# A change to a kernel

A Trainium2 kernel in raw Bass. Each change is traced through the code before it is run; then its result is given, and at the end why.

## The inputs

The reference program's inputs, by name, type and shape:

~~~text
L0_attn_x: float32 [2, 4096, 256]
L0_attn_time_mix_r: float32 [1, 1, 256]
L0_attn_time_mix_k: float32 [1, 1, 256]
L0_attn_time_mix_v: float32 [1, 1, 256]
L0_attn_W_r: float32 [256, 256]
L0_attn_W_k: float32 [256, 256]
L0_attn_W_v: float32 [256, 256]
L0_attn_W_o: float32 [256, 256]
L0_attn_time_decay: float32 [16, 16]
L0_attn_time_first: float32 [16, 16]
L0_attn_ln_gamma: float32 [256]
L0_attn_ln_beta: float32 [256]
L0_ffn_wqkv: float32 [2, 256, 1536]
L0_ffn_q_scale: float32 [2, 64]
L0_ffn_k_scale: float32 [2, 64]
L0_ffn_wo: float32 [2, 512, 256]
L0_ffn_ln_g: float32 [2, 256]
L0_ffn_ln_b: float32 [2, 256]
L0_ffn_w1: float32 [2, 256, 1364]
L0_ffn_b1: float32 [2, 1364]
L0_ffn_w2: float32 [2, 682, 256]
L0_ffn_b2: float32 [2, 256]
~~~

## The kernel

This version passes the check below. Parts that the changes do not touch are left out, as marked.

~~~python
from contextlib import ExitStack
import numpy as np
import concourse.bass as bass
from concourse import mybir
F32 = mybir.dt.float32
F32R = mybir.dt.float32r
ALU = mybir.AluOpType
ACT = mybir.ActivationFunctionType
AX_X = mybir.AxisListType.X
NB = 2
T = 4096
NWIN = T // 128
NG = NB * NWIN
C = 256
CH = 256
# ... lines 16 to 21 stand in the diff
EPS_LN = 1e-5
VEC = {"mix_r": 0, "mix_k": 2, "mix_v": 4, "decay": 6, "first": 8, "gamma": 10, "beta": 12,
       "lg": 14, "lb": 18, "b1a": 22, "b1g": 34}
NVEC = 46
class Queues:
    def __init__(self, nc, ctx):
# ... lines 28 to 30 left out
    def op(self, eng, fn, waits=(), sig=None, by=1):
        mark = None
        if sig is not None:
            if sig not in self.sems:
                self.sems[sig] = self.ctx.enter_context(self.nc.semaphore(sig))
                self.count[sig] = 0
            self.count[sig] += by
            mark = (sig, self.count[sig])
        self.q[eng].append((fn, [w for w in waits if w is not None], sig, by))
        return mark
    def run(self, eng, e):
        seen = {}
        for fn, waits, sig, by in self.q[eng]:
            for s, v in waits:
                if seen.get(s, 0) < v:
                    e.wait_ge(self.sems[s], v)
                    seen[s] = v
            if fn is None:
                continue
            ins = fn(e)
            if sig is not None:
                ins.then_inc(self.sems[sig], by)
def build(nc, x, wrkvo, wqkv, wo, w1, w2, b2, vec, qsk, tab, ident_d, grp_d, mask_d, out):
    ctx = ExitStack()
    with ctx:
# ... lines 56 to 60 left out
        def sb(name, shape, c=ctx, dt=F32):
            return c.enter_context(nc.sbuf_tensor(name, [128] + shape, dt))
        def pair(name, shape):
            return [sb(name + p, shape, dt=F32R) for p in "hl"]
        def weight_scratch(name, shape):
            return [nc.dram_tensor(name + p, tuple([128] + shape), F32, kind="Internal").ap() for p in "hl"]
        wq_d = weight_scratch("wq_scratch", [2, 1536])
        wo_d = weight_scratch("wo_scratch", [4, 256])
        w1_d = weight_scratch("w1_scratch", [2, 1386])
        w2_d = weight_scratch("w2_scratch", [6, 256])
# ... lines 71 to 77 stand in the diff
        W2 = pair("W2", [6, 256])
        wdec = sb("wdec", [2])
        wu = sb("wu", [2])
        epsw = sb("epsw", [1])
        mhalf = sb("mhalf", [16])
        gsc = sb("gsc", [NB, 2])
        gsh = sb("gsh", [NB, 2])
        def V(name, i):
            return vecs[:, VEC[name] + i:VEC[name] + i + 1]
# ... lines 87 to 94 stand in the diff
            return op("pool", lambda e: e.tensor_tensor(ap, ap, mhalf[:, 0:w], ALU.pow), [src, MH], sig)
        EPSM = op("dve", lambda e: e.memset(epsw[:, :], EPS_W), [], "cst")
        m = op("act", lambda e: e.activation(wdec[:, :], vecs[:, VEC["decay"]:VEC["decay"] + 2], ACT.Exp),
               [LD0], "wdec_e")
        m = op("dve", lambda e: e.tensor_scalar(wdec[:, :], wdec[:, :], -1.0, None, ALU.mult), [m, LD0], "wdec")
        WU = op("dve", lambda e: e.tensor_tensor(wu[:, :], wdec[:, :], vecs[:, VEC["first"]:VEC["first"] + 2],
                                                 ALU.add), [m], "wdec")
        held = [[] for _ in range(8)]
        turn = [0]
        def bank():
            b = turn[0] % 8
            turn[0] += 1
            free, held[b] = held[b], None
            return b, list(free)
        def before(name, n, *rest):
            return M[(name, n, *rest)] if n >= 0 else None
        with ExitStack() as c1:
            xc = sb("xc", [4, 2, 256], c1)
            mvs = sb("mvs", [2, 2, 6], c1)
# ... lines 114 to 121 stand in the diff
            aS = sb("aS", [2, 2, CH + 1], c1)
            Bc = sb("Bc", [NB, 2], c1)
            q1 = sb("q1", [2, 2, CH], c1)
            km = sb("km", [2, 2, CH], c1)
            BS = sb("BS", [2, 2, CH], c1)
            q2 = sb("q2", [2, CH], c1)
            f = sb("f", [2, 4, 2, CH], c1)
            n2 = sb("n2", [2, 2, CH], c1)
            num = sb("num", [2, 2, CH], c1)
            den = sb("den", [2, 2, CH], c1)
            rw = sb("rw", [2, 2, CH], c1)
            gmv = sb("gmv", [NB, 2, 2], c1)
            gtm = sb("gtm", [NB, 2, 4], c1)
            raw = sb("raw", [2, 768], c1)
            Wc = sb("Wc", [3, 2, 256], c1)
# ... lines 137 to 143 stand in the diff
                for c in range(2):
                    w = op("dve", lambda e, m_=m_, c=c, name=name: e.tensor_scalar(
                        Wc[:, m_, c, :], Wp1[:, m_, c, :], V(name, c), None, ALU.mult), [LDW, LD0], "wmix")
                    WMIX = op("dve", lambda e, m_=m_, c=c: e.tensor_tensor(
                        Wp1[:, m_, c, :], Wp1[:, m_, c, :], Wc[:, m_, c, :], ALU.subtract), [w], "wmix")
            op("dve", lambda e: e.memset(xT[:, :, :, 0:1], 0.0), [], "cst")
            op("dve", lambda e: e.memset(mS[:, :, :, 0:1], LOW), [], "cst")
# ... lines 151 to 156 stand in the diff
            def load_chunk(n):
                b, j = chunks[n]
                M["ldx", n] = dma(xc[:, n % 4, :, :],
                                  x[b, j * CH:(j + 1) * CH, :].rearrange("(w p) c -> p w c", p=128),
                                  [before("xtr", n - 4)], f"ldx{n % 4}")
            def r_stats(n):
# ... lines 163 to 167 left out
                r = op("dve", lambda e: e.tensor_scalar(rsd[:, p, :], mva[:, p, :, 1], EPS_LN, None, ALU.add),
                       [g], "a_rs")
                M["rsd", n] = inv_sqrt(rsd[:, p, :], r, "a_rq")
            def r_norm(n):
                p = n % 2
                for w in range(2):
                    M["xn", n] = op("dve", lambda e, w=w: e.tensor_scalar(
                        xc[:, n % 4, w, :], xc[:, n % 4, w, :], mva[:, p, w, 0:1], rsd[:, p, w:w + 1],
                        ALU.subtract, ALU.mult), [M["rsd", n]], "xn")
            def r_turn(n):
                p = n % 2
                k, free = bank()
                for c in range(2):
                    for w in range(2):
                        M["xtr", n] = op("pe", lambda e, c=c, w=w: e.transpose(
                            PS[:, k, c * 256 + w * 128:c * 256 + (w + 1) * 128],
                            xc[:, n % 4, w, c * 128:(c + 1) * 128], ident[:, :]),
                            [M["xn", n], LD0] + free, "xtr" if (c, w) == (1, 1) else None)
                last = None
                used = before("rkv", n - 2, 1)
                if n >= 2:
                    last = op("act", lambda e: e.activation(xT[:, p, :, 0:1], xT[:, p, :, CH:CH + 1], ACT.Copy),
                              [used, M["xT", n - 2]], "xTc")
                M["xT", n] = op("act", lambda e: e.activation(
                    xT[:, p, :, 1:CH + 1], PS[:, k, :].rearrange("p (c t) -> p c t", c=2), ACT.Copy),
                    [M["xtr", n], last, used, CST], "xT")
# ... lines 194 to 201 stand in the diff
                            for a, W in enumerate((Wp1, Wc)):
                                M["rkv", n, i] = op("pe", lambda e, g=g, c=c, a=a, W=W, k=k, wsel=wsel: e.matmul(
                                    PS[:, k, g * 256:(g + 1) * 256], W[:, wsel, c, g * 128:(g + 1) * 128],
                                    xT[:, p, c, a:a + CH], start=(c + a == 0), stop=(c + a == 2)),
                                    [M["xT", n], WMIX] + free, "rkv" if (g, c, a) == (1, 1, 1) else None)
                    ws = [M["rkv", n, i], before(last, n - R)] + ([before("evv", n - R)] if i == 1 else [])
                    M["ev", n, i] = op("act", lambda e, k=k, dst=dst, fn=fn, R=R: e.activation(
                        dst[:, n % R, :, :], PS[:, k, :].rearrange("p (g t) -> p g t", g=2), fn), ws, "ev")
                    held[k] = [M["ev", n, i]]
            def r_carry_max(n):
                if n >= 2:
                    M["msc0", n] = op("pool", lambda e: e.tensor_copy(mS[:, n % 4, :, 0:1],
                                                                      mS[:, (n - 2) % 4, :, CH:CH + 1]),
                                      [M["msc", n - 2], before("q1", n - 4)], "msc0")
            def r_carry_acc(n):
                p = n % 2
                if n >= 2:
                    M["asc0", n] = op("pool", lambda e: e.tensor_copy(aS[:, p, :, 0:1], aS[:, p, :, CH:CH + 1]),
                                      [M["asc", n - 2], M["n1", n - 2]], "asc0")
            def r_max(n):
                s, p = n % 4, n % 2
# ... lines 223 to 235 stand in the diff
                p = n % 2
                M["ec", n] = op("act", lambda e: e.activation(q1[:, p, :, :], q1[:, p, :, :], ACT.Exp),
                                [M["q1", n]], "ec")
                M["ed", n] = op("act", lambda e: e.activation(km[:, p, :, :], km[:, p, :, :], ACT.Exp),
                                [M["km", n]], "ed")
            def r_sum(n):
                b, p = chunks[n][0], n % 2
                for g in range(2):
                    M["bsc", n] = op("dve", lambda e, g=g: e.tensor_tensor_scan(
                        BS[:, p, g, :], q1[:, p, g, :], km[:, p, g, :], Bc[:, b, g:g + 1], ALU.mult, ALU.add),
                        [M["ec", n], M["ed", n], before("Bc", n - 2), before("bS", n - 2), CST], "bsc")
                M["Bc", n] = op("dve", lambda e: e.tensor_copy(Bc[:, b, :], BS[:, p, :, CH - 1]), [M["bsc", n]], "Bc")
            def r_log(n):
# ... lines 249 to 252 left out
                if n >= 2:
                    c = op("pool", lambda e: e.tensor_copy(bS[:, s, :, 0:1], bS[:, (n - 2) % 3, :, CH:CH + 1]),
                           [M["bS", n - 2], before("q2", n - 3)], "bSc")
                M["bS", n] = op("pool", lambda e: e.tensor_tensor(bS[:, s, :, 1:CH + 1], mS[:, n % 4, :, 1:CH + 1],
                                                                  BS[:, p, :, :], ALU.add),
                                [M["lB", n], c, before("q2", n - 3), CST], "bS")
            def r_q(n):
# ... lines 260 to 266 stand in the diff
                    M["f", n, i] = op("dve", lambda e, i=i, o=o: e.tensor_scalar(f[:, p, i, :, :], q2[:, :, :], 0.0,
                                                                                 None, o), used, "f")
                for i, o in ((3, ALU.max), (2, ALU.min)):
                    for g in range(2):
                        M["f", n, i] = op("dve", lambda e, i=i, g=g, o=o: e.tensor_scalar(
                            f[:, p, i, g, :], q2[:, g, :], wu[:, g:g + 1], 0.0, ALU.subtract, o), used, "f")
            def r_exps(n):
                p = n % 2
                for i, sc_ in ((1, -1.0), (3, -1.0), (0, 1.0), (2, 1.0)):
# ... lines 276 to 283 stand in the diff
                c = M.get(("asc0", n))
                for g in range(2):
                    M["asc", n] = op("dve", lambda e, g=g: e.tensor_tensor_scan(
                        aS[:, p, g, 1:CH + 1], f[:, p, 0, g, :], f[:, p, 1, g, :], aS[:, p, g, 0:1], ALU.mult, ALU.add),
                        [M["xe", n, 0], M["evv", n], c, CST], "asc")
                M["dn", n] = op("dve", lambda e: e.scalar_tensor_tensor(
                    out=den[:, p, :, :], in0=f[:, p, 2, :, :], scalar=epsw[:, 0:1], in1=f[:, p, 3, :, :],
                    op0=ALU.add, op1=ALU.add), [M["xe", n, 2], M["xe", n, 3], EPSM, before("rw", n - 2)], "dn")
                M["n1", n] = op("dve", lambda e: e.tensor_tensor(num[:, p, :, :], f[:, p, 2, :, :], aS[:, p, :, 0:CH],
                                                                 ALU.mult),
                                [M["xe", n, 2], M["asc", n], before("rw", n - 2)], "n1")
# ... lines 295 to 302 left out
            def r_gate(n):
                p = n % 2
                M["num", n] = op("pool", lambda e: e.tensor_tensor(num[:, p, :, :], num[:, p, :, :], n2[:, p, :, :],
                                                                   ALU.add), [M["n1", n], M["n2", n]], "num")
                M["ns", n] = op("pool", lambda e: e.tensor_tensor(num[:, p, :, :], num[:, p, :, :], sg[:, n % 8, :, :],
                                                                  ALU.mult), [M["num", n], M["ev", n, 2]], "ns")
            def r_out(n):
                b, j = chunks[n]
                p = n % 2
                M["rw", n] = op("dve", lambda e: e.tensor_tensor(rw[:, p, :, :], num[:, p, :, :], den[:, p, :, :],
                                                                 ALU.mult),
                                [M["ns", n], M["rd", n], before("str", n - 2), before("bst", n - 2)], "rw")
# ... lines 315 to 317 left out
                M["str", n] = dma(rwkv_d[b, :, :, j * CH:(j + 1) * CH].rearrange("g p t -> p g t"), rw[:, p, :, :],
                                  [M["rw", n]], f"str{p}")
            def weight_pieces(l):
                w = w1[l].rearrange("(k p) n -> p k n", p=128)
                A, tl = slice(0, 128), slice(0, TAIL)
                ps = [(WQ, lambda t, k=k, o=o: t[:, k, o:o + 768], A, 768,
                       [(A, 0, 768, wqkv[l, k * 128:(k + 1) * 128, o:o + 768], 0)])
                      for k in range(2) for o in (0, 768)]
                ps += [(WO, lambda t, k=k: t[:, k:k + 2, :].rearrange("p k n -> p (k n)"), A, 512,
                        [(A, 0, 512, wo[l, k * 128:(k + 2) * 128, :].rearrange("(k p) n -> p k n", p=128), 2)])
                       for k in (0, 2)]
                for k in range(2):
                    ps.append((W1, lambda t, k=k: t[:, k, 0:640], A, 640, [(A, 0, 640, w[:, k, 0:640], 0)]))
                    ps.append((W1, lambda t, k=k: t[:, k, 640:1386], A, 746,
                               [(A, 0, 640, w[:, k, HID:HID + 640], 0), (A, 640, TAIL, w[:, k, 640:HID], 0),
                                (A, 704, TAIL, w[:, k, HID + 640:2 * HID], 0)]))
                ps += [(W2, lambda t, k=k, m=m: t[:, k:k + m, :].rearrange("p k n -> p (k n)"), A, m * 256,
                        [(A, 0, m * 256, w2[l, k * 128:(k + m) * 128, :].rearrange("(k p) n -> p k n", p=128), m)])
                       for k, m in ((0, 3), (3, 2))]
                ps.append((W2, lambda t: t[0:TAIL + 1, 5, :], slice(0, TAIL + 1), 256,
                           [(tl, 0, 256, w2[l, 640:HID, :], 0), (slice(TAIL, TAIL + 1), 0, 256, b2[l:l + 1, :], 0)]))
# ... lines 339 to 341 left out
            def load_piece(i):
                l, (tiles, view, rows, n, parts) = todo[i]
                used = SPLIT[i - 2] if i >= 2 else None
                zero = None
                if n == 746:
                    zero = op("pool", lambda e: e.memset(raw[:, i % 2, 640 + TAIL:704], 0.0), [used], "w_z")
                for r, c, w, src, k in parts:
                    dst = raw[r, i % 2, c:c + w]
                    m = dma(dst.rearrange("p (k n) -> p k n", k=k) if k else dst, src, [used], f"w_ld{i % 2}")
                LW[i] = [m, zero]
            def split_piece(i):
# ... lines 353 to 359 stand in the diff
                for a in (0, 1):
# ... lines 361 to 367 stand in the diff
                      (2, r_turn), (3, r_rkv), (1, r_norm), (3, r_carry_max), (9, r_carry_acc),
                      (0, r_stats)]
            todo = [(l, p) for l in (1, 0) for p in weight_pieces(l)]
            split_load = {(1 if i < half else 5) + i: i for i in range(2 * half)}
            SPLIT = []
            WST = None
            load_chunk(0)
            load_chunk(1)
            for t in range(N + 13):
# ... lines 377 to 381 left out
                if t - 1 in split_load:
                    split_piece(split_load[t - 1])
                    if len(SPLIT) == half:
# ... lines 385 to 387 left out
            SPLIT_DONE = [SPLIT[-1], WST]
# ... lines 389 to 392 left out
            G1 = op("pe", lambda e: e.matmul(PS[:, 0, 0:4], grp[:, :], gmv[:, :, :, 0].rearrange("p b g -> p (b g)"),
                                             start=True, stop=True), [m, M["xT", N - 1], M["ev", N - 1, 1], LDW], "g1")
            m = op("dve", lambda e: e.tensor_copy(gtm[:, :, :, 0], PS[:, 0, 0:4].rearrange("p (b g) -> p b g", b=2)),
                   [G1], "g2")
            m = op("dve", lambda e: e.tensor_tensor(gtm[:, :, :, 1], gmv[:, :, :, 0], gtm[:, :, :, 0], ALU.subtract),
                   [m], "g2")
            m = op("dve", lambda e: e.tensor_tensor(gtm[:, :, :, 2], gtm[:, :, :, 1], gtm[:, :, :, 1], ALU.mult),
                   [m], "g2")
            m = op("dve", lambda e: e.tensor_tensor(gtm[:, :, :, 3], gtm[:, :, :, 2], gmv[:, :, :, 1], ALU.add),
                   [m], "g2")
            G3 = op("pe", lambda e: e.matmul(PS[:, 1, 0:4], grp[:, :], gtm[:, :, :, 3].rearrange("p b g -> p (b g)"),
                                             start=True, stop=True), [m], "g1")
            m = op("dve", lambda e: e.tensor_scalar(gsc[:, :, :], PS[:, 1, 0:4].rearrange("p (b g) -> p b g", b=2),
                                                    EPS_LN, None, ALU.add), [G3], "g2")
            m = inv_sqrt(gsc[:, :, :].rearrange("p b g -> p (b g)"), m, "g4")
            for b in range(NB):
                m2 = op("dve", lambda e, b=b: e.tensor_tensor(gsc[:, b, :], gsc[:, b, :],
                                                              vecs[:, VEC["gamma"]:VEC["gamma"] + 2], ALU.mult),
                        [m], "g2")
            m = op("dve", lambda e: e.tensor_tensor(gtm[:, :, :, 1], gtm[:, :, :, 0], gsc[:, :, :], ALU.mult),
                   [m2], "g2")
            for b in range(NB):
                GN = op("dve", lambda e, b=b: e.tensor_tensor(gsh[:, b, :], vecs[:, VEC["beta"]:VEC["beta"] + 2],
# ... lines 416 to 427 stand in the diff
        mv0 = sb("mv0", [2])
        r0 = sb("r0", [1])
        y = sb("y", [NY, 256])
        tb = sb("tb", [2, 256])
        rt = sb("rt", [2, 256])
        hT = pair("hT", [2, 129])
# ... lines 434 to 439 left out
        qT = pair("qT", [4, 128])
# ... lines 441 to 443 left out
        kk = sb("kk", [2, 2, 4, 128], dt=F32R)
        vv = sb("vv", [NV, 8, 64])
# ... lines 446 to 449 left out
        PT = sb("PT", [8, 256])
        ro = sb("ro", [8])
        oS = sb("oS", [8, 64])
        oT = pair("oT", [4, 128])
        x2 = sb("x2", [NX, 256])
# ... lines 455 to 458 left out
        z = sb("z", [2, 256])
        zf = sb("zf", [2, 2, 128])
        zT = pair("zT", [2, 256])
        Gl = sb("Gl", [4, 256])
        uT = pair("uT", [6, 256])
        os_ = sb("os", [2, 256])
# ... lines 465 to 471 stand in the diff
        LD2 = dma(qsks[:, :, :], qsk, [END], "ld2")
        M = {}
        def first_win(n):
            return n % NWIN == 0
        def place(n):
            l, g = divmod(n, NG)
            return l, g, g // NWIN, g % NWIN
        def mm3(dst, L, R, start, stop, waits, sig):
            prods = ((0, 0), (1, 0), (0, 1))
            for i, (a, b) in enumerate(prods):
                last = op("pe", lambda e, a=a, b=b, i=i: e.matmul(dst, L(a), R(b), start=start and i == 0,
                                                                  stop=stop and i == 2),
                          waits, sig if i == 2 else None)
            return last
        def high(dst, src, waits, sig):
            return op("act", lambda e: e.activation(dst, src, ACT.Copy), waits, sig)
        def low(dst, src, hi, waits, sig, eng="dve"):
            return op(eng, lambda e: e.tensor_tensor(dst, src, hi.bitcast(F32), ALU.subtract), waits, sig)
        WREADY = {}
        def loads(n):
            l, g, b, w = place(n)
# ... lines 493 to 499 stand in the diff
                M["lxi", n] = dma(xin[:, n % 2, :], x[b, w * 128:(w + 1) * 128, :], [before("x1", n - 2)],
                                  f"lxi{n % 2}")
        def load_y(n):
            l, g, b, w = place(n)
            rows = slice(w * 128, (w + 1) * 128)
            if l:
                M["y", n] = dma(y[:, n % NY, :], y_d[b, rows, :], [M["x2", n - NY], M["sty", g]], f"ly{n % 4}")
        def load_tab(n):
            l, g, b, w = place(n)
            rows = slice(w * 128, (w + 1) * 128)
            M["ltb", n] = dma(tb[:, n % 2, :], tab[rows, :], [before("rt", n - 2)], f"ltb{n % 2}")
        def load_x1(n):
            l, g, b, w = place(n)
            if l:
                M["lx1", n] = dma(x1i[:, n % 2, :], x1_d[b, w * 128:(w + 1) * 128, :],
                                  [M["stx", g], M["os", n - 2] if g >= 2 else None], f"lx1{n % 2}")
        def pre_norm(n):
            l, g, b, w = place(n)
# ... lines 518 to 535 stand in the diff
            held[k] = [a]
            M["stx", n] = dma(x1_d[b, w * 128:(w + 1) * 128, :], x1[:, n % 2, :], [a], f"stx{n % 2}")
            a = op("dve", lambda e: e.bn_stats(st0[:, 0:6], x1[:, n % 2, :]), [a], "ps")
            a = op("dve", lambda e: e.bn_aggr(mv0[:, :], st0[:, 0:6]), [a, before("y0", n - 1)], "ps")
            a = op("dve", lambda e: e.tensor_scalar(r0[:, :], mv0[:, 1:2], EPS_LN, None, ALU.add), [a], "ps")
            M["r0", n] = inv_sqrt(r0[:, :], a, "r0")
        def pre_y(n):
            if n < NG:
                M["y", n] = M["y0", n] = op("dve", lambda e: e.tensor_scalar(
                    y[:, n % NY, :], x1[:, n % 2, :], mv0[:, 0:1], r0[:, 0:1], ALU.subtract, ALU.mult),
                    [M["r0", n], before("x2", n - NY)], "y0")
        def a_rt(n):
            l = n // NG
            M["rt", n] = op("pool", lambda e: e.tensor_tensor(rt[:, n % 2, :], tb[:, n % 2, :], qsks[:, l, :],
                                                              ALU.mult),
                            [M["ltb", n], LD2, before("rope", n - 2, 0)], "rt")
        def a_hT(n):
            k, free = bank()
            for c in range(2):
                t = op("pe", lambda e, c=c: e.transpose(PS[:, k, c * 128:(c + 1) * 128],
                                                        y[:, n % NY, c * 128:(c + 1) * 128], ident[:, :]),
                       [M["y", n]] + free, "p1" if c else None)
            used = before("p2", n - 1, 2)
            if first_win(n):
                c0 = [op("dve", lambda e, a=a: e.memset(hT[a][:, 1, 0:1].bitcast(F32), 0.0), [used], "hTc") for a in (0, 1)]
            else:
                c0 = [op("act", lambda e: e.activation(hT[0][:, 1, 0:1], hT[0][:, 1, 128:129].bitcast(F32), ACT.Copy),
                         [used, M["hTh", n - 1]], "hTa"),
                      op("dve", lambda e: e.tensor_copy(hT[1][:, 1, 0:1], hT[1][:, 1, 128:129].bitcast(F32)),
                         [used, M["hT", n - 1][-1]], "hTc")]
            src = PS[:, k, 0:256].rearrange("p (c t) -> p c t", c=2)
            h = M["hTh", n] = high(hT[0][:, :, 1:129], src, [t, used] + c0, "hTh")
            lo = low(hT[1][:, :, 1:129], src, hT[0][:, :, 1:129], [h] + c0, "hTl")
            held[k] = [lo]
            M["hT", n] = c0 + [h, lo]
        def a_qkv(n, i):
            l = n // NG
            k, free = bank()
            M["qb", n, i] = k
            for c in range(2):
                M["p2", n, i] = mm3(PS[:, k, :], lambda a, c=c: hT[a][:, c, 1 - c:129 - c],
                                    lambda a, c=c: WQ[a][:, c, i * 512:(i + 1) * 512], c == 0, c == 1,
                                    M["hT", n] + free + [WREADY.get(("q", l))], "p2" if c else None)
        def a_square(n, i):
            k = M["qb", n, i]
            M["sq", n, i] = op("act", lambda e: e.activation(sq[:, i * 512:(i + 1) * 512], PS[:, k, :], ACT.Square),
                               [M["p2", n, i], before("ss", n - 1)], "sq")
        def a_rope(n, i):
            k = M["qb", n, i]
            X = PS[:, k, :].rearrange("p (h d) -> p h d", h=8)
            A = Ar[:, i * 512:(i + 1) * 512].rearrange("p (h d) -> p h d", h=8)
# ... lines 587 to 589 left out
            ws = [M["sq", n, i], M["rt", n], before("p3", n - 1, i), before("kr" if i else "qr", n - 1)]
            op("dve", lambda e: e.tensor_tensor(A, X, t0.broadcast_to([128, 8, 64]), ALU.mult), ws)
            op("dve", lambda e: e.tensor_tensor(B[:, :, 0:32], X[:, :, 32:64],
                                                t1[:, :, 0:32].broadcast_to([128, 8, 32]), ALU.mult), ws)
# ... lines 594 to 596 left out
        def a_v(n):
            k = M["qb", n, 2]
            src = PS[:, k, :].rearrange("p (h d) -> p h d", h=8)
            s = n % NV
            used = before("p6", n - NV + 1, 1)
# ... lines 602 to 614 left out
        def a_scale(n):
            M["rs", n] = inv_sqrt(rs[:, n % 2, :], M["rsm", n], "rs")
            A = Ar[:, 512:1024].rearrange("p (h d) -> p h d", h=8)
# ... lines 618 to 622 left out
        def a_qkT(n, i):
            k, free = bank()
# ... lines 625 to 628 left out
            used = [before("p4", n - 1, 1)] + (before("kqd" if i else "qqd", n - 1) or [])
# ... lines 630 to 635 left out
        def a_stack(n, i):
            lo_, hi_ = slice(0, 64), slice(64, 128)
            done = []
            for par, own, other in ((0, lo_, hi_), (1, hi_, lo_)):
                for a, rows in enumerate((own, other)):
                    src = kh if i else qT[a]
                    dst = kk[rows, n % 2, par, :, :] if i else qq[rows, par, :, :]
# ... lines 643 to 648 left out
        def b_scores(n, q):
            c0, c1 = cols(n)
            ks = [bank(), bank()]
            for h in range(4 * q, 4 * q + 4):
                p0 = 64 * (h % 2)
                k, free = ks[h % 2]
                dst = PS[:, k, (h // 2 % 2) * 256 + c0:(h // 2 % 2) * 256 + c1]
                c = h // 2
                side = n % 2 if first_win(n) else slice(0, 2)
                ws = M["kqd", n] + M["qqd", n] + free
# ... lines 659 to 675 left out
        def b_exp(n, q):
            c0, c1 = cols(n)
# ... lines 678 to 681 left out
        def b_turn(n, j):
            c0, c1 = cols(n)
            k, free = bank()
# ... lines 685 to 689 left out
            used = before("p6", n - 1, j // 2)
            src = PS[:, k, :].rearrange("p (h j) -> p h j", h=2)[:, :, c0:c1]
            M["PT", n, j] = high(PT[:, 2 * j:2 * j + 2, c0:c1], src, [M["p5", n, j], used], "pt")
            held[k] = [M["PT", n, j]]
        def b_pv(n, q):
            sides = [n % 2] if first_win(n) else [1 - n % 2, n % 2]
            k, free = bank()
            ws = [M["PT", n, 2 * q], M["PT", n, 2 * q + 1], M["v", n]] + free
# ... lines 698 to 708 left out
            M["on", n, q] = op("dve", lambda e: e.tensor_tensor(
                oS[:, r, :], O, ro[:, r].unsqueeze(2).broadcast_to([128, 4, 64]), ALU.mult),
                [M["p6", n, q], M["ro", n, q], before("p7", n - 1)], "on")
            held[k] = [M["on", n, q]]
        def c_oT(n):
            k, free = bank()
# ... lines 715 to 722 left out
        def c_wo(n):
            l = n // NG
            k, free = bank()
# ... lines 726 to 732 left out
        def c_shift(n):
            s = n % 3
            ws = [M["x2", n], before("z", n - 3)]
            if first_win(n):
                if n:
                    ws.append(op("dve", lambda e: e.memset(h2[0:1, s, :], 0.0), [before("z", n - 3)], "h2z"))
            else:
                dma(h2[0:1, s, :], x2[127:128, (n - 1) % NX, 128:256], ws, f"h2{s}")
            M["h2", n] = dma(h2[1:128, s, :], x2[0:127, n % NX, 128:256], ws, f"h2{s}")
        def c_stats(n):
            a0 = op("dve", lambda e: e.bn_stats(st1[:, 0:6], x2[:, n % NX, 0:128]), [M["x2", n]], "ls")
            a = op("dve", lambda e: e.bn_stats(st1[:, 6:12], h2[:, n % 3, :]), [M["h2", n]], "ls")
            a = op("dve", lambda e: e.bn_aggr(mv1[:, n % 2, :], st1[:, :]), [a0, a, before("z", n - 2)], "ls")
            a = op("dve", lambda e: e.tensor_scalar(r1[:, n % 2, :], mv1[:, n % 2, 1:2], EPS_LN, None, ALU.add), [a], "ls")
            M["r1", n] = inv_sqrt(r1[:, n % 2, :], a, "r1")
        def c_z(n):
            used = before("p10", n - 2)
            op("dve", lambda e: e.tensor_scalar(z[:, n % 2, 0:128], x2[:, n % NX, 0:128], mv1[:, n % 2, 0:1], r1[:, n % 2, 0:1],
                                                ALU.subtract, ALU.mult), [M["r1", n], M["h2", n], used])
            M["z", n] = op("dve", lambda e: e.tensor_scalar(z[:, n % 2, 128:256], h2[:, n % 3, :], mv1[:, n % 2, 0:1], r1[:, n % 2, 0:1],
                                                            ALU.subtract, ALU.mult), [M["r1", n], used], "z")
        def c_zT(n):
            l = n // NG
            k, free = bank()
            for c in range(2):
                M["p10", n] = op("pe", lambda e, c=c: e.transpose(PS[:, k, c * 128:(c + 1) * 128],
                                                                  z[:, n % 2, c * 128:(c + 1) * 128], ident[:, :]),
                                 [M["z", n]] + free, "p10" if c else None)
            for c in range(2):
                m = op("act", lambda e, c=c: e.activation(
                    zf[:, n % 2, c, :], PS[:, k, c * 128:(c + 1) * 128], ACT.Identity, bias=V("lb", 2 * l + c),
                    scale=V("lg", 2 * l + c)), [M["p10", n], before("zT", n - 2)], "zf")
            held[k] = [m]
            used = before("p11", n // 2 - 1, 2)
            half = slice(n % 2 * 128, n % 2 * 128 + 128)
            h = high(zT[0][:, :, half], zf[:, n % 2, :, :], [m, used], "zTh")
            M["zT", n] = low(zT[1][:, :, half], zf[:, n % 2, :, :], zT[0][:, :, half], [h, used], "zTl", "pool")
        def c_mlp(m, part):
# ... lines 771 to 773 left out
            if part < 2:
                j0 = 2 * part
# ... lines 776 to 781 left out
            for k, free, o, wcol, w in prods:
                for c in range(2):
                    done = mm3(PS[0:w, k, o * 256:o * 256 + 256],
                               lambda a, c=c, wcol=wcol, w=w: W1[a][:, c, wcol:wcol + w], lambda a, c=c: zT[a][:, c, :],
                               c == 0, c == 1, [M["zT", 2 * m], M["zT", 2 * m + 1], WREADY.get(("1", l))] + free,
                               "p11" if c else None)
                M["p11", m, part] = done
                if k == kg:
                    gdone = done
            for j in glus:
                lo, hi = (64, 64 + TAIL) if j == 5 else (0, 128)
                o = j % 2 * 256
                bi = vecs[lo:hi, VEC["b1g"] + 6 * l + j:VEC["b1g"] + 6 * l + j + 1]
                M["gl", m, j] = op("act", lambda e, lo=lo, hi=hi, o=o, bi=bi, j=j: e.activation(
                    Gl[lo:hi, j % 4, :], PS[lo:hi, kg, o:o + 256], ACT.Gelu, bias=bi),
                    [gdone, M["u", m, 0] if part == 2 else before("u", m - 1, 2 - part)], "gl")
            for j in glus:
                if j == 5:
                    s, w, gl = PS[0:TAIL, kg, 256:512], TAIL, Gl[64:64 + TAIL, 1, :]
                else:
                    s, w, gl = PS[:, ka, j % 2 * 256:j % 2 * 256 + 256], 128, Gl[:, j % 4, :]
                bi = vecs[0:w, VEC["b1a"] + 6 * l + j:VEC["b1a"] + 6 * l + j + 1]
                M["glu", m, part] = op("dve", lambda e, s=s, w=w, gl=gl, bi=bi, j=j: e.scalar_tensor_tensor(
                    out=Gl[0:w, j % 4, :], in0=s, scalar=bi, in1=gl, op0=ALU.add, op1=ALU.mult),
                    [M["p11", m, part], M["gl", m, j]], "glu")
            held[kg] = [M["glu", m, part], M["gl", m, glus[-1]]]
            held[ka] = [M["glu", m, part]]
# ... lines 809 to 826 stand in the diff
            held[k] = [a]
            rows = slice(w * 128, (w + 1) * 128)
            if l == 0:
                M["sto", n] = M["sty", g] = dma(y_d[b, rows, :], os_[:, n % 2, :], [a], f"sto{n % 2}")
                return
            a = M["os", n] = op("pool", lambda e: e.tensor_tensor(os_[:, n % 2, :], os_[:, n % 2, :],
                                                                  x1i[:, n % 2, :], ALU.add),
                                [a, M["lx1", n]], "os")
            M["sto", n] = dma(out[b, rows, :], os_[:, n % 2, :], [a], f"sto{n % 2}")
        def reload(key, pairs, last):
            for dst, src in pairs:
                WREADY[key, 1] = dma(dst.bitcast(F32), src, [last, SPLIT_DONE[-1]], "w_re" + key)
        def at_switch(fn):
            return lambda n: fn(n) if n == NG - 1 else None
        re_q = at_switch(lambda n: reload("q", [(WQ[a][:, :, :], wq_d[a]) for a in (0, 1)], M["p2", n, 2]))
# ... lines 842 to 848 stand in the diff
            return lambda n, *rest: stage(n, *rest) if n % 2 == odd else None
        ORDER = [
            (0, pre_norm), (1, pre_y),
            (10, c_z), (9, c_stats), (3, a_scale),
            (8, c_wo), (8, re_o), (8, c_shift), (7, c_oT), (5, b_exp, 1), (11, parity(c_zT, 1)), (6, b_pv, 0),
            (12, pairs(c_mlp, None), 0), (13, pairs(c_w2, 0)),
# ... lines 855 to 911 left out
def kernel(**inputs):
# ... lines 913 to 919 left out
    vec = _np.zeros((128, NVEC), _np.float32)
# ... lines 921 to 935 left out
    wrkvo = _np.stack([a["L0_attn_W_" + n].T for n in "rkvo"])
# ... lines 937 to 948 left out
~~~

## The check

Each version is built for the chip and then run in the instruction-level simulator with its race detector on. The run must end, and the outputs must be finite and agree with the reference within bounds. A version can fail by a data race, a semaphore race, a deadlock, NaN or inf, wrong values, a read of memory that it has not written, or a refusal by the build. The simulator fills memory that was never written with NaN and refuses most reads of bytes that still belong to an earlier tile. The race detector takes semaphore waits and drains, with what follows from them, as order. Queue order serves between TensorE's matmuls and transposes, except in the row-tile case below; on another engine it does not order a compute instruction's write after an earlier compute instruction's read, whatever the distance. It also counts as data races, when nothing orders them, two engines on one PSUM bank and 32-partition quadrant, reads included; two matmuls from different row tiles of one tiling mode into one bank and quadrant; and two Pool instructions in which different Q7 cores both read or both write the same 16 partitions, the cores being counted from each operand's start partition. A wait on an engine's compute instruction covers its earlier compute instructions. Most reads of SBUF or PSUM bytes last written under another tensor's name are refused, padding included.

## Change 1, to the kernel above

~~~diff
--- before.py
+++ after.py
@@ -16,6 +16,7 @@
 NCH = T // CH
 HID = 682
 TAIL = HID - 5 * 128
+STK = 64 + TAIL + 1
 LOW = -1.0e38
 MASKED = -1.0e30
 EPS_W = 1e-8
@@ -71,7 +72,7 @@
         PS = ctx.enter_context(nc.psum_tensor("ps", [128, 8, 512], F32))
         ident = sb("ident", [128])
         vecs = sb("vecs", [NVEC])
-        Wp = sb("Wp", [2, 256])
+        Wp = pair("Wp", [2, 256])
         WQ = pair("WQ", [2, 1536])
         WO = pair("WO", [4, 256])
         W1 = pair("W1", [2, 1386])
@@ -87,8 +88,7 @@
         def dma(dst, src, waits, sig):
             return op("sp", lambda e: e.dma_start(dst, src), waits, sig, 16)
         dma(ident[:, :], ident_d, [], "ld0")
-        dma(vecs[:, :], vec, [], "ld0")
-        LD0 = dma(Wp[:, :, :], wrkvo[3].rearrange("(k p) n -> p k n", p=128), [], "ld0")
+        LD0 = dma(vecs[:, :], vec, [], "ld0")
         MH = op("pool", lambda e: e.memset(mhalf[:, :], -0.5), [], "mh")
         def inv_sqrt(ap, src, sig):
             w = ap.shape[-1]
@@ -114,8 +114,8 @@
             mva = sb("mva", [2, 2, 2], c1)
             rsd = sb("rsd", [2, 2], c1)
             xT = sb("xT", [2, 2, CH + 1], c1)
-            kS = sb("kS", [6, 2, CH], c1)
-            vS = sb("vS", [7, 2, CH], c1)
+            kS = sb("kS", [5, 2, CH], c1)
+            vS = sb("vS", [6, 2, CH], c1)
             sg = sb("sg", [8, 2, CH], c1)
             mS = sb("mS", [4, 2, CH + 1], c1)
             bS = sb("bS", [3, 2, CH + 1], c1)
@@ -137,7 +137,9 @@
             Wp1 = sb("Wp1", [3, 2, 256], c1)
             grp = sb("grp", [128], c1)
             bst = sb("bst", [NB, 2, NCH, 6], c1)
+            wpf = sb("wpf", [2, 256], c1)
             dma(grp[:, :], grp_d, [], "ldw")
+            dma(wpf[:, :, :], wrkvo[3].rearrange("(k p) n -> p k n", p=128), [], "ldw")
             LDW = dma(Wp1[:, :, :, :].rearrange("p m k n -> p (m k) n"),
                       wrkvo[0:3].rearrange("m (k p) n -> p (m k) n", p=128), [], "ldw")
             for m_, name in enumerate(("mix_r", "mix_k", "mix_v")):
@@ -151,6 +153,10 @@
             op("dve", lambda e: e.memset(aS[:, :, :, 0:1], 0.0), [], "cst")
             op("dve", lambda e: e.memset(Bc[:, :, :], 0.0), [], "cst")
             CST = op("dve", lambda e: e.memset(bS[:, :, :, 0:1], LOW), [], "cst")
+            w = op("act", lambda e: e.activation(Wp[0][:, :, :], wpf[:, :, :], ACT.Copy), [LDW], "wps")
+            WPS = op("pool", lambda e: e.tensor_tensor(Wp[1][:, :, :], wpf[:, :, :], Wp[0][:, :, :].bitcast(F32),
+                                                       ALU.subtract), [w, LDW], "wps2")
+            W2Z = op("pool", lambda e: e.memset(W2[0][:, 5, :].bitcast(F32), 0.0), [], "w2z")
             M = {}
             chunks = [(b, j) for j in range(NCH) for b in range(NB)]
             N = len(chunks)
@@ -194,8 +200,8 @@
                 held[k] = [M["xT", n]]
             def r_rkv(n):
                 p = n % 2
-                for i, wsel, dst, fn, R, last in ((2, 0, sg, ACT.Sigmoid, 8, "ns"), (0, 1, kS, ACT.Copy, 6, "q2"),
-                                                  (1, 2, vS, ACT.Copy, 7, "n2")):
+                for i, wsel, dst, fn, R, last in ((2, 0, sg, ACT.Sigmoid, 8, "ns"), (0, 1, kS, ACT.Copy, 5, "q2"),
+                                                  (1, 2, vS, ACT.Copy, 6, "n2")):
                     k, free = bank()
                     for g in range(2):
                         for c in range(2):
@@ -223,13 +229,13 @@
                 c = M.get(("msc0", n))
                 for g in range(2):
                     M["msc", n] = op("dve", lambda e, g=g: e.tensor_tensor_scan(
-                        mS[:, s, g, 1:CH + 1], wdec[:, g:g + 1].broadcast_to([128, CH]), kS[:, n % 6, g, :],
+                        mS[:, s, g, 1:CH + 1], wdec[:, g:g + 1].broadcast_to([128, CH]), kS[:, n % 5, g, :],
                         mS[:, s, g, 0:1], ALU.add, ALU.max), [M["ev", n, 0], c, WU, CST, before("bS", n - 4)], "msc")
                 for g in range(2):
                     M["q1", n] = op("dve", lambda e, g=g: e.scalar_tensor_tensor(
                         out=q1[:, p, g, :], in0=mS[:, s, g, 0:CH], scalar=wdec[:, g:g + 1], in1=mS[:, s, g, 1:CH + 1],
                         op0=ALU.add, op1=ALU.subtract), [M["msc", n], before("bsc", n - 2)], "q1")
-                M["km", n] = op("pool", lambda e: e.tensor_tensor(km[:, p, :, :], kS[:, n % 6, :, :],
+                M["km", n] = op("pool", lambda e: e.tensor_tensor(km[:, p, :, :], kS[:, n % 5, :, :],
                                                                   mS[:, s, :, 1:CH + 1], ALU.subtract),
                                 [M["msc", n], before("bsc", n - 2)], "km")
             def r_weights(n):
@@ -260,7 +266,7 @@
                 s, p = n % 3, n % 2
                 for g in range(2):
                     M["q2", n] = op("dve", lambda e, g=g: e.scalar_tensor_tensor(
-                        out=q2[:, g, :], in0=bS[:, s, g, 0:CH], scalar=wdec[:, g:g + 1], in1=kS[:, n % 6, g, :],
+                        out=q2[:, g, :], in0=bS[:, s, g, 0:CH], scalar=wdec[:, g:g + 1], in1=kS[:, n % 5, g, :],
                         op0=ALU.add, op1=ALU.subtract), [M["bS", n], before("f", n - 1, 2)], "q2")
                 used = [M["q2", n], before("dn", n - 2), before("n1", n - 2), before("n2", n - 2)]
                 for i, o in ((1, ALU.max), (0, ALU.min)):
@@ -276,8 +282,8 @@
                     M["xe", n, i] = op("act", lambda e, i=i, sc_=sc_: e.activation(
                         f[:, p, i, :, :], f[:, p, i, :, :], ACT.Exp, scale=sc_), [M["f", n, i]], "xe")
                 M["evv", n] = op("pool", lambda e: e.tensor_tensor(f[:, p, 1, :, :], f[:, p, 1, :, :],
-                                                                   vS[:, n % 7, :, :], ALU.mult), [M["xe", n, 1]], "evv")
-                M["n2", n] = op("pool", lambda e: e.tensor_tensor(n2[:, p, :, :], f[:, p, 3, :, :], vS[:, n % 7, :, :],
+                                                                   vS[:, n % 6, :, :], ALU.mult), [M["xe", n, 1]], "evv")
+                M["n2", n] = op("pool", lambda e: e.tensor_tensor(n2[:, p, :, :], f[:, p, 3, :, :], vS[:, n % 6, :, :],
                                                                   ALU.mult), [M["xe", n, 3], before("num", n - 2)], "n2")
             def r_acc(n):
                 p = n % 2
@@ -353,7 +359,9 @@
                 l, (tiles, view, rows, n, parts) = todo[i]
                 src = raw[rows, i % 2, 0:n]
                 ws = LW[i] + ([] if l else [WST])
-                h = op("act", lambda e: e.activation(view(tiles[0]), src, ACT.Copy), ws, "w_hi")
+                h = op("act", lambda e: e.activation(view(tiles[0]), src, ACT.Copy), ws + [W2Z], "w_hi")
+                if n == 256:
+                    h = op("act", lambda e: e.activation(W2[0][64:STK, 5, :], src, ACT.Copy), ws + [W2Z], "w_hi")
                 SPLIT.append(op("pool", lambda e: e.tensor_tensor(view(tiles[1]), src, view(tiles[0]).bitcast(F32),
                                                                   ALU.subtract), ws + [h], "w_lo"))
             def store_layer():
@@ -361,7 +369,8 @@
                     for d, t in ((wq_d, WQ), (wo_d, WO), (w1_d, W1)):
                         dma(d[a], t[a][:, :, :].bitcast(F32), [SPLIT[-1]], "w_st")
                     dma(w2_d[a][:, 0:5, :], W2[a][:, 0:5, :].bitcast(F32), [SPLIT[-1]], "w_st")
-                    m = dma(w2_d[a][0:TAIL + 1, 5, :], W2[a][0:TAIL + 1, 5, :].bitcast(F32), [SPLIT[-1]], "w_st")
+                    r = slice(0, TAIL + 1 if a else STK)
+                    m = dma(w2_d[a][r, 5, :], W2[a][r, 5, :].bitcast(F32), [SPLIT[-1]], "w_st")
                 return m
             ORDER1 = [(11, r_logden), (7, r_log), (11, r_gate), (12, r_out),
                       (9, r_exps), (5, r_weights), (11, r_recip), (10, r_acc), (8, r_q), (6, r_sum), (4, r_max),
@@ -416,12 +425,13 @@
                                                               gtm[:, b, :, 1], ALU.subtract), [m], "g2")
             STORED = [M["str", N - 1], M["str", N - 2]]
         U = 2 * NG
-        NY, NV, NX = 9, 5, 7
+        NY, NV, NX = 8, 5, 7
         mask = sb("mask", [2, 256])
         qsks = sb("qsks", [2, 256])
         xin = sb("xin", [2, 256])
         rk = sb("rk", [2, 2, 128])
-        nT = sb("nT", [2, 128])
+        nF = sb("nF", [2, 128])
+        nT = pair("nT", [2, 128])
         x1 = sb("x1", [2, 256])
         x1i = sb("x1i", [2, 256])
         st0 = sb("st0", [6])
@@ -465,7 +475,7 @@
         first = [GN] + STORED + SPLIT_DONE
         op("dve", lambda e: e.memset(uT[0][0:64, 5, :].bitcast(F32), 1.0), first, "end")
         op("dve", lambda e: e.memset(h2[0:1, :, :], 0.0), [], "end")
-        END = op("dve", lambda e: e.memset(uT[1][0:64, 5, :].bitcast(F32), 0.0), [], "end")
+        END = op("dve", lambda e: e.memset(uT[0][64:128, 5, :].bitcast(F32), 0.0), [], "end")
         for eng in ("pe", "act", "pool", "sp"):
             op(eng, None, [END])
         dma(mask[:, :, :], mask_d, [END], "ld2")
@@ -493,7 +503,7 @@
             rows = slice(w * 128, (w + 1) * 128)
             if l == 0:
                 M["lrk", n] = dma(rk[:, n % 2, :, :], rwkv_d[b, :, :, rows].rearrange("g p t -> p g t"),
-                                  [before("nT", n - 2)] + STORED, f"lrk{n % 2}")
+                                  [before("nF", n - 2)] + STORED, f"lrk{n % 2}")
         def load_x(n):
             l, g, b, w = place(n)
             if l == 0:
@@ -518,18 +528,19 @@
             if l:
                 return
             for c in range(2):
-                M["nT", n] = op("pool", lambda e, c=c: e.tensor_scalar(
-                    nT[:, c, :], rk[:, n % 2, c, :], gsc[:, b, c:c + 1], gsh[:, b, c:c + 1], ALU.mult, ALU.add),
-                    [M["lrk", n], before("p0", n - 1), GN], "nT")
+                M["nF", n] = op("pool", lambda e, c=c: e.tensor_scalar(
+                    nF[:, c, :], rk[:, n % 2, c, :], gsc[:, b, c:c + 1], gsh[:, b, c:c + 1], ALU.mult, ALU.add),
+                    [M["lrk", n], before("nT", n - 1), GN], "nF")
+            h = high(nT[0][:, :, :], nF[:, :, :], [M["nF", n], before("p0", n - 1)], "nTh")
+            M["nT", n] = low(nT[1][:, :, :], nF[:, :, :], nT[0][:, :, :], [h, before("p0", n - 1)], "nTl", "pool")
         def pre_mm(n):
             l, g, b, w = place(n)
             if l:
                 return
             k, free = bank()
             for c in range(2):
-                M["p0", n] = op("pe", lambda e, c=c: e.matmul(PS[:, k, 0:256], nT[:, c, :], Wp[:, c, :],
-                                                              start=(c == 0), stop=(c == 1)),
-                                [M["nT", n]] + free, "p0" if c else None)
+                M["p0", n] = mm3(PS[:, k, 0:256], lambda a, c=c: nT[a][:, c, :], lambda a, c=c: Wp[a][:, c, :],
+                                 c == 0, c == 1, [M["nT", n], WPS] + free, "p0" if c else None)
             a = M["x1", n] = op("dve", lambda e: e.tensor_tensor(x1[:, n % 2, :], PS[:, k, 0:256], xin[:, n % 2, :],
                                                                  ALU.add),
                                 [M["p0", n], M["lxi", n], before("y0", n - 2), before("stx", n - 2)], "x1")
@@ -809,18 +820,24 @@
         def c_u(m, part):
             used = before("p12", 2 * m - 1)
             A = slice(0, 128)
-            for r, j, g in (((A, slice(2 * part, 2 * part + 2), slice(2 * part, 2 * part + 2)),) if part < 2 else
-                            ((A, slice(4, 5), slice(0, 1)), (slice(0, TAIL), slice(5, 6), slice(1, 2)))):
+            parts = ((A, slice(2 * part, 2 * part + 2), slice(2 * part, 2 * part + 2)),) if part < 2 else \
+                ((A, slice(4, 5), slice(0, 1)), (slice(0, TAIL), slice(5, 6), slice(1, 2)))
+            for r, j, g in parts:
                 h = high(uT[0][r, j, :], Gl[r, g, :], [M["glu", m, part], used], "uh")
-                M["u", m, part] = low(uT[1][r, j, :], Gl[r, g, :], uT[0][r, j, :], [h, used], "ul", "pool")
+                dst = uT[1][r, j, :] if r is A else uT[0][64:64 + TAIL, j, :]
+                M["u", m, part] = low(dst, Gl[r, g, :], uT[0][r, j, :], [h, used], "ul", "pool")
         def c_w2(n):
             l, g, b, w = place(n)
             k, free = bank()
-            for j in range(6):
-                kk = 128 if j < 5 else TAIL + 1
-                M["p12", n] = mm3(PS[:, k, 0:256], lambda a, j=j, kk=kk: uT[a][0:kk, j, n % 2 * 128:n % 2 * 128 + 128],
-                                  lambda a, j=j, kk=kk: W2[a][0:kk, j, :], j == 0, j == 5,
-                                  [M["u", n // 2, 0], M["u", n // 2, 1], M["u", n // 2, 2], WREADY.get(("2", l))] + free, "p12" if j == 5 else None)
+            cl = slice(n % 2 * 128, n % 2 * 128 + 128)
+            ws = [M["u", n // 2, 0], M["u", n // 2, 1], M["u", n // 2, 2], WREADY.get(("2", l))] + free
+            for j in range(5):
+                mm3(PS[:, k, 0:256], lambda a, j=j: uT[a][:, j, cl], lambda a, j=j: W2[a][:, j, :], j == 0, False,
+                    ws, None)
+            op("pe", lambda e: e.matmul(PS[:, k, 0:256], uT[0][0:STK, 5, cl], W2[0][0:STK, 5, :], start=False,
+                                        stop=False), ws)
+            M["p12", n] = op("pe", lambda e: e.matmul(PS[:, k, 0:256], uT[0][0:TAIL + 1, 5, cl],
+                                                      W2[1][0:TAIL + 1, 5, :], start=False, stop=True), ws, "p12")
             a = M["x3", n] = op("dve", lambda e: e.tensor_tensor(os_[:, n % 2, :], PS[:, k, 0:256], x2[:, n % NX, :],
                                                                  ALU.add),
                                 [M["p12", n], before("sto", n - 2)], "x3")
@@ -842,7 +859,7 @@
         re_o = at_switch(lambda n: reload("o", [(WO[a][:, :, :], wo_d[a]) for a in (0, 1)], M["p8", n]))
         re_1 = at_switch(lambda n: reload("1", [(W1[a][:, :, :], w1_d[a]) for a in (0, 1)], M["p11", n // 2, 2]))
         re_2 = at_switch(lambda n: reload("2", [(W2[a][r, j, :], w2_d[a][r, j, :]) for a in (0, 1) for r, j in (
-            (slice(0, 128), slice(0, 5)), (slice(0, TAIL + 1), slice(5, 6)))], M["p12", n]))
+            (slice(0, 128), slice(0, 5)), (slice(0, TAIL + 1 if a else STK), slice(5, 6)))], M["p12", n]))
         def pairs(stage, which):
             return lambda n, *rest: stage(n // 2 if which is None else n - 1 + which, *rest) if n % 2 else None
         def parity(stage, odd):
~~~

### Trace

1. The hunks, in order.
- `STK = 64 + TAIL + 1`; TAIL = 682 − 640 = 42, so STK = 107.
- `Wp` becomes an F32R pair; its load leaves "ld0", so LD0 = 32.
- `kS` ring 6→5, `vS` ring 7→6, with every index.
- New `wpf`, loaded on "ldw" (LDW = 48); split into `Wp[0]` (act, "wps") and `Wp[1]` (pool, "wps2"); `W2Z` zeroes `W2[0][:, 5, :]`.
- `split_piece` adds an act copy into `W2[0][64:107, 5, :]`; `store_layer` and `re_2` move rows 0:107 for a = 0.
- NY 9→8; `nF` new, `nT` a pair; `lrk` waits on `nF`; `pre_mm` uses `mm3`.
- `END` now zeroes `uT[0][64:128, 5, :]`.
- `c_u` writes the tail's low part to `uT[0][64:106, 5, :]`; `c_w2` uses two matmuls for j = 5.

2. Loads. Two DMAs on "ld0", three on "ldw"; each wait is for the full total (32, 48), so no partial count is used. `wpf` is read only by instructions waiting on LDW. `pre_mm` waits on WPS, which follows `w`.

3. `kS` ring of 5. Does the wait point to a mark already made and cover all readers? `r_rkv` has lag 3, so `ev n,0` is issued at t = n+3 and needs `M["q2", n-5]`; `r_q` has lag 8, t = (n−5)+8 = n+3. ORDER1 lists `(8, r_q)` before `(3, r_rkv)`, so the key exists (n = 5: t = 8, q2 0 first). Readers of the slot: `msc` (DVE, earlier than q2, covered), `q2`, and `km` on pool. q2 waits `bS` of the same chunk, a later pool instruction than `km`, which covers it.

4. `vS` ring of 6. `ev n,1` needs `n2` and `evv` of n−6; `r_exps` at t = (n−6)+9 = n+3, listed before `r_rkv`. Both pool readers are waited on by name. Cycle? q2 n−5 depends on bS n−5 (t = n+2) and f n−6; n2 n−6 on xe n−6, issued on act ahead of `ev n`. Every wait names an already queued instruction, so no cycle forms.

5. `W2Z` against later writers. Every act high copy waits `W2Z`. The memset covers rows 43:64, which `store_layer` and the matmul read over 0:107; rows 0:43 and 64:107 come from the copies. The store waits `SPLIT[-1]`, a pool instruction later than `W2Z`. Is `n == 256` unique? Piece widths are 768, 512, 640, 746, 768, 512, 256: only the tail. The pool subtract waits the second `h`, which covers the first. The copy of the layer split second (`l` = 0) waits WST through `ws`. `re_2` writes 0:107 after `p12 n`, the last TensorE reader, and WREADY is the last DMA's total on "w_re2".

6. The new act copy reads `raw[0:43]` and writes partitions 64:107. Both span 43 partitions and start at quadrant boundaries. The Trainium skill does not say whether ScalarE input and output may start at different partitions; the printed lines give no ground for a refusal, and a small risk stays.

7. `pre_norm`. `nF n` waits `nT n-1` (pool low, itself behind the act high), so both readers of `nF` are done. `h` and the low wait `p0 n-1`, the last reader of `nT`. `M["nF", n]` is the c = 1 instruction and covers c = 0. `rk` is read only by `nF`, matching the `lrk` wait. The low has the same partitions on all operands. `mm3`: start on c = 0, i = 0, stop on c = 1, i = 2.

8. NY = 8. `y0 n` at lag 1 needs `x2 n-8`, made by `c_wo` at lag 8: t = n, one trip before t = n+1. The position of `load_y` in ORDER is left out.

9. `uT[1][:, 5, :]` lost its memset. Is it still read? `mm3` in `c_w2` runs j < 5 only, and both tail matmuls read `uT[0]`. No read remains. `uT[0][:, 5]`: rows 0:64 set to 1.0, rows 64:128 to 0.0, both by DVE before END.

10. Tail arithmetic. First matmul, rows 0:107: 0:42 u_hi·W_hi; row 42 1·b2_hi; rows 43:64 1·0; rows 64:106 u_lo·W_hi; row 106 0·b2_hi. Second: u_hi·W_lo plus 1·b2_lo. These are the three old products, and the accumulation starts at j = 0.

11. Row tiles in `c_w2`. The K = 107 and K = 43 matmuls both start at partition 0, the same row position as the K = 128 ones before them, so queue order serves in bank k.

12. The pool low in `c_u`, part 2, tail: `tensor_tensor(uT[0][64:106, 5], Gl[0:42, 1], uT[0][0:42, 5])`. Inputs share start 0; the output starts at 64. The Trainium skill, "GPSIMD Engine Reference", states that core k owns partitions 16k..16k+15 for ordinary compute and that consecutive Pool instructions are no barrier between cores. The check counts cores from each operand's start, so this write uses cores 0, 1, 2 on partitions 64–79, 80–95, 96–105, while a full-width instruction uses cores 4, 5, 6 there.

13. Is there another Pool access to those bytes by a different core? The bytes `uT[0][64:106, 5, :]` are written on pool only by this same instruction each m, with the same cores, and the next one waits `used` = `p12 2m-1`, which waited `u m-1,2`. The neighbouring full-width lows read `uT[0][:, 4, :]` and `uT[0][:, 0:4, :]` and write `uT[1]`: other bytes. The immediately preceding low (j = 4, rows A) writes partitions 64–105 of `uT[1]` with cores 4–6, and no wait lies between the two: the tail low waits only on `h` and `used`. The rule names "the same 16 partitions", not the same bytes.

14. Does the passing code contain such a pair? All its printed pool instructions start every operand at partition 0, so one core always serves one group. `a_stack` copies across halves (`rows` own/other), but its engine lines are left out. The new low is thus the only printed Pool instruction with shifted cores.

15. Following the rule as worded, for m = 0, part 2: instruction X writes `uT[1][0:128, 4]`, core 4 on partitions 64–79; instruction Y writes `uT[0][64:106, 5]`, core 0 on 64–79. Y's waits: "uh" of the second act high, whose waits are `glu 0,2` and `used` (None at m = 0). The act high was queued with no wait on X's "ul". Nothing links X to Y except the pool queue, which is no barrier between cores. Two Pool instructions, different cores, both writing the same 16 partitions, unordered.

16. Weighing. Rings, loads, initialisation and arithmetic close in steps 2–11. The cross-partition act copy (step 6) and the shifted pool output are possible refusals without printed support. The pair in step 15 is unordered on every schedule and meets the detector's Pool rule as stated, at the first `c_u` part 2. If the rule needs overlapping bytes, step 13 shows none and the version passes. The forecast is a data race.

Verdict before the run: it fails with a data race (chance of passing: 40 in 100).

### Result

The version failed with a data race.

~~~text
RaceCondition: Serialization hazard (Pool instruction with Q7 core 4 writing SBUF partitions 64-79 then Pool instruction with Q7 core 0 writing SBUF partitions 64-79): the earlier instruction is Pool instruction #485 and engine Pool is only synchronized with Pool instructions through #483 when the current instruction issues; two Q7 cores both reading, or both writing, the same 16 SBUF partitions at the same time can corrupt data and hang the Pool engine (seen on trn2 hardware). Make the Pool engine wait for the earlier instruction's completion before it issues the current one.
Earlier instruction:
I-53077 :  PL TensorTensor wait:S[uh]>=3 out=[dt.float32r@uTl_set+1024:[[1536, 128], [1, 256]]] in=[dt.float32@Gl_set:[[1024, 128], [1, 256]], dt.float32@uTh_set+1024:[[1536, 128], [1, 256]]] op=AluOpType.subtract  update:S[ul]++1
Current instruction:
I-53079 :  PL TensorTensor wait:S[uh]>=4 out=[dt.float32r@uTh_set+99584:[[1536, 42], [1, 256]]] in=[dt.float32@Gl_set+256:[[1024, 42], [1, 256]], dt.float32@uTh_set+1280:[[1536, 42], [1, 256]]] op=AluOpType.subtract  update:S[ul]++1
~~~

## Trying a fix

Steps 12 to 15 found it. #485 is the j = 4 low, core 4 writing partitions 64-79 of `uT[1]`; the current one is the tail low, core 0 there through its output start of 64. It waits only for `uh` >= 4, and Pool is synchronized through #483. Moving this low to DVE also protects every later Pool write.

~~~diff
--- before.py
+++ after.py
@@ -826,5 +826,6 @@
                 h = high(uT[0][r, j, :], Gl[r, g, :], [M["glu", m, part], used], "uh")
                 dst = uT[1][r, j, :] if r is A else uT[0][64:64 + TAIL, j, :]
-                M["u", m, part] = low(dst, Gl[r, g, :], uT[0][r, j, :], [h, used], "ul", "pool")
+                how = ([h, used], "ul", "pool") if r is A else ([h, used, M["u", m, part]], "glu", "dve")
+                M["u", m, part] = low(dst, Gl[r, g, :], uT[0][r, j, :], *how)
         def c_w2(n):
             l, g, b, w = place(n)
~~~

No printed Pool instruction then has a shifted output. The DVE low waits for the j = 4 mark, so its own mark covers both lows for `c_w2` and for the reuse of `Gl`. Signal `glu` stays on one engine, and no semaphore is added. Both inputs start at partition 0, and the tail `glu` already crosses from 64 to 0 on DVE. The remaining risk is a second fault in the tail matmuls or the last reload, which the stopped run had not reached. Chance of passing: 85 in 100.

The patched version passed the check.

The run confirms that the tail low passes on VectorE; the patched version was not run on a chip. The patch cures the fault, since no printed Pool operand of `c_u` starts off partition 0 any more. It also adds an order that the Pool rule does not need once the low is on VectorE: the tail low now waits for the j = 4 low, and so does the VectorE work queued after it. Adding the j = 4 mark to the waits in `c_w2` and the Gelu instead would avoid that. The reuse of `glu` was not tested alone.

## Why change 1 failed

The deciding rule comes from the check: two unordered Pool instructions may not write the same 16 partitions from different Q7 cores, counted from each operand's start, even on different bytes. Before the change this low wrote `uT[1][r, j, :]` from partition 0, so the cores matched. The message reports corruption and hangs seen on trn2; the Trainium skill, "GPSIMD Engine Reference", agrees that consecutive Pool instructions are no barrier.

The trace in hindsight. Step 15 decided it, and the result settles step 16's doubt: the pair shares no bytes (`uTl`, `uTh`) and is still refused. One slip: step 9's "both by DVE before END"; the 0.0 memset of `uT[0][64:128, 5, :]` is `END` itself, with no effect on the outcome. The possible refusals did not occur: the build accepted both the shifted Pool output and step 6's act copy, which the patched version keeps. Steps 8 and 14 noted left-out lines (`load_y` in ORDER, the engines of `a_stack`).

To carry over. When a change gives a Pool operand a start partition different from that of other Pool instructions, count Q7 cores from each operand's start and check that semaphore waits or a drain, directly or through what follows from them, order any two instructions whose different cores both write, or both read, one 16-partition group, even in different tensors.
